# A change to a kernel

A Trainium2 kernel in raw Bass. Each change is traced through the code before it is run; then its result is given, and at the end why.

## The inputs

From the reference program:

~~~python
kernel_name = 'mk_gnn_preln_d2_gnn_r64_96c50f'
~~~

The reference program's inputs, by name, type and shape:

~~~text
x: float32 [50000, 128]
src: int32 [12500]
dst: int32 [12500]
edge_attr_128: float32 [12500, 128]
edge_weight1: float32 [12500, 1]
L0_gnn_W_in: float32 [128, 128]
L0_gnn_b_in: float32 [128]
L0_gnn_Wq: float32 [2, 128, 128]
L0_gnn_bq: float32 [2, 128]
L0_gnn_Wk: float32 [2, 128, 128]
L0_gnn_bk: float32 [2, 128]
L0_gnn_Wv: float32 [2, 128, 128]
L0_gnn_bv: float32 [2, 128]
L0_gnn_We: float32 [2, 1, 128]
L0_gnn_Wskip: float32 [2, 128, 128]
L0_gnn_bskip: float32 [2, 128]
L0_gnn_Wbeta: float32 [2, 384, 1]
L0_gnn_bn_gamma: float32 [2, 128]
L0_gnn_bn_beta: float32 [2, 128]
L1_gnn_u: float32 [64, 128]
L1_gnn_W1a: float32 [256, 256]
L1_gnn_b1a: float32 [256]
L1_gnn_W1b: float32 [256, 128]
L1_gnn_b1b: float32 [128]
L1_gnn_W2a: float32 [384, 256]
L1_gnn_b2a: float32 [256]
L1_gnn_W2b: float32 [256, 128]
L1_gnn_b2b: float32 [128]
~~~

## The kernel

This version passes the check below. Parts that the changes do not touch are left out, as marked.

~~~python
from collections import namedtuple
from contextlib import ExitStack, contextmanager
import concourse.bass as bass
from concourse import mybir
ALU = mybir.AluOpType
ACT = mybir.ActivationFunctionType
F32 = mybir.dt.float32
I32 = mybir.dt.int32
NODES, EDGES, D, HEADS, LAYERS = 50000, 12500, 128, 4, 2
HD = D // HEADS
TILE, TILES = 125, 4
CH = TILE * TILES
# ... lines 13 to 22 left out
def made(k):
    return k + AHEAD + 1
# ... lines 25 to 46 left out
def phase(nc, name, also=()):
# ... lines 48 to 56 left out
    with ExitStack() as ctx:
        yield Group(
            sb=lambda n, s, d=F32: ctx.enter_context(nc.sbuf_tensor(f"{name}_{n}", s, d)),
            ps=lambda n, s=(128, 512): ctx.enter_context(nc.psum_tensor(f"{name}_{n}", list(s), F32)),
# ... lines 61 to 68 left out
def hold(sp, seen, sem, value):
    sp.wait_ge(sem, value)
# ... lines 71 to 88 left out
def by_tile(ps):
    return ps[:, 0:CH].rearrange("f (j p) -> f j p", j=TILES)
def in_order(t, ordered):
    return t.rearrange("f (p j) -> f j p", j=TILES) if ordered else t.rearrange("f (j p) -> f j p", j=TILES)
def prepare(nc, a, w, scratch, early):
    with phase(nc, "prep") as ph, nc.Block() as block:
# ... lines 95 to 108 left out
        ps = ph.ps("small")
        psg = ph.ps("gate")
        n_loads = []
        @block.sync
        def _(sp):
# ... lines 114 to 117 left out
            for l in range(LAYERS):
                load(w.Wskip[:, l], a["L0_gnn_Wskip"][l])
            load(w2u[:], a["L1_gnn_W2a"][256:384])
            for l in range(LAYERS):
                load(w.Wq[:, l], a["L0_gnn_Wq"][l])
                load(w.Wk[:, l], a["L0_gnn_Wk"][l])
                load(w.Wv[:, l], a["L0_gnn_Wv"][l])
# ... lines 125 to 136 left out
        def _(act):
# ... lines 138 to 142 left out
            with nc.allow_non_contiguous_dma(reason="one word a partition"):
# ... lines 144 to 147 left out
                load(w.bskip[:], a["L0_gnn_bskip"].rearrange("l f -> f l"))
# ... lines 149 to 153 left out
                for name, t in (("bq", w.bq), ("bk", w.bk), ("bv", w.bv),
# ... lines 155 to 157 left out
                load(w.b1a[:], a["L1_gnn_b1a"].rearrange("(h f) -> f h", h=2))
                load(w.b1b[:], a["L1_gnn_b1b"].rearrange("(f o) -> f o", o=1))
            load(w.We[:], a["L0_gnn_We"].rearrange("l o f -> o l f"))
# ... lines 161 to 163 left out
        def _(pool):
            pool.memset(win[:], -1).then_inc(pool_made, 1)
            pool.memset(ones[:], 1.0).then_inc(ones_made, 1)
            pool.memset(w.ident[:], 0.0).then_inc(ones_made, 1)
            pool.memset(w.heads[:], 0.0).then_inc(ones_made, 1)
            pool.memset(w.blocks[:], 0.0).then_inc(ones_made, 1)
# ... lines 170 to 173 left out
            pool.affine_select(out=w.ident[:], in_=w.ident[:], compare_op=ALU.not_equal, fill=1.0, base=0,
# ... lines 175 to 177 left out
        def _(dve):
            n = 0
            def after(ins):
                nonlocal n
                n += 1
                ins.then_inc(dve_made, 1)
                dve.wait_ge(dve_made, n)
            dve.wait_ge(dst_loaded, 48)
            dve.tensor_tensor(cont[:], win[:, 1:CH + 2], win[:, 0:CH + 1], ALU.is_equal).then_inc(flags_made, 1)
            dve.wait_ge(loaded, all_loaded)
            dve.wait_ge(ones_made, 8)
            for h in range(HEADS):
                dve.memset(w.heads[h * HD:(h + 1) * HD, h * HD + 31:h * HD + 32], float(HD) ** -0.5)
                dve.memset(w.blocks[h * HD:(h + 1) * HD, h * HD:(h + 1) * HD], 1.0)
            for l in range(LAYERS):
                after(dve.tensor_tensor(gate_cols[:, l, 0:1], beta3[:, l, 0:1], beta3[:, l, 2:3], ALU.add))
                after(dve.tensor_tensor(gate_cols[:, l, 1:2], beta3[:, l, 1:2], beta3[:, l, 2:3], ALU.subtract))
                after(dve.tensor_scalar(w.gate_out[:, l], ones[:], gate_cols[:, l, 0:1], None, ALU.mult))
                after(dve.tensor_scalar(gate_x[:, l], ones[:], gate_cols[:, l, 1:2], None, ALU.mult))
            dve.wait_ge(pe_made, 1)
            after(dve.tensor_copy(wskipT[:].rearrange("p l f -> p (l f)"), ps[:, 0:LAYERS * D]))
# ... lines 199 to 205 stand in the diff
            after(dve.tensor_scalar(endi[:], lifted[:], float(NOWHERE), None, ALU.add))
            dve.sem_inc(dve_made, 99 - n)
        @block.tensor
        def _(pe):
            pe.wait_ge(loaded, all_loaded)
            pe.wait_ge(ones_made, 8)
            for l in range(LAYERS):
                last = pe.transpose(ps[:, l * D:(l + 1) * D], w.Wskip[:, l], w.ident[:])
            last.then_inc(pe_made, 1)
            pe.wait_ge(dve_made, 4 * LAYERS + 1)
            for l in range(LAYERS):
                pe.matmul(psg[:, l * D:(l + 1) * D], wskipT[:, l], gate_x[:, l], start=True, stop=True)
                pe.matmul(psg[:, LAYERS * D + l:LAYERS * D + l + 1], gate_x[:, l], w.bskip[:, l:l + 1], start=True, stop=True)
            for h in range(2):
                last = pe.matmul(psg[:, 300 + h:301 + h], w2u[:, h * 128:(h + 1) * 128], ucol[:], start=True, stop=True)
            last.then_inc(pe_made, 1)
def norm_stats(dve, x, st, stats_made):
    for j in range(x.shape[1]):
# ... lines 224 to 236 left out
def norm_relu(act, xn, x, rstd, nb, sem):
    for j in range(x.shape[1]):
        last = act.activation(xn[:, j], x[:, j], ACT.Relu, bias=nb[:, j:j + 1], scale=rstd[:, j:j + 1])
    last.then_inc(sem, 1)
def to_T(pe, ps, rows, ident, sem):
    for j in range(TILES):
        last = pe.transpose(ps[:, j * TILE:(j + 1) * TILE], rows[:, j], ident[0:TILE, 0:TILE])
    last.then_inc(sem, 1)
def to_rows(pe, ps, t, ident, ordered, sem):
    for j in range(TILES):
        last = pe.transpose(ps[0:TILE, j * D:(j + 1) * D], tile_cols(t, j, ordered), ident[:])
    last.then_inc(sem, 1)
def first_layer_in(nc, a, w, scratch, early, edge):
    U, X, DST, SRC, HALF = 6, 18, 4, 5, TILES // 2
    chunks = NCHUNK + 2 * ECHUNK
    rounds = chunks // U
    with phase(nc, "first", (early.written, early.flagged)) as ph:
# ... lines 254 to 260 left out
        h0, sig = ph.sb("h0", [128, 2, CH]), ph.sb("sig", [128, 2, CH])
        h1, y = ph.sb("h1", [128, DST, CH]), ph.sb("y", [128, SRC, CH])
        cont, ywn = ph.sb("cont", [128, 2, CH]), ph.sb("ywn", [128, CH])
        psT, psW, psX, psZ = ([ph.ps(f"{n}{s}") for s in range(2)] for n in ("psT", "psW", "psX", "psZ"))
# ... lines 265 to 268 left out
        names = "stats rstd nb xn xn2 xT h0 w_in h1 xz sig y ystats ywn"
# ... lines 270 to 275 left out
        def h1_of(k):
            q, r = k % U, k // U
            return h1[:, q] if q < DST else (edge.hd if q == DST else edge.hs)[:, r]
# ... lines 279 to 281 left out
        with nc.Block() as block:
            @block.sync
            def _(sp):
# ... lines 285 to 290 left out
                def load_index(k):
# ... lines 292 to 320 left out
                steps(chunks, [(-6, load_index), (0, load), (3, store_x), (11, load_flags), (17, store_h), (20, store_y)])
# ... lines 322 to 328 left out
            def _(pool):
# ... lines 330 to 344 left out
                steps(chunks, [(0, fetch)])
            @block.vector
            def _(dve):
                n = 0
                def after(ins):
                    nonlocal n
                    n += 1
                    ins.then_inc(root_step, 1)
                    dve.wait_ge(root_step, n)
# ... lines 354 to 382 left out
                def make_xn(k):
                    q, s = k % U, k // U % 2
                    dve.wait_ge(m.nb, made(k // U))
                    dve.wait_ge(m.xT, made(k - 2))
# ... lines 387 to 390 left out
                def make_y(k):
# ... lines 392 to 394 left out
                    dve.wait_ge(m.sig, kept(k))
                    dve.wait_ge(m.ystats, kept(k, U))
                    dve.wait_ge(y_stored[q], 16 * (k // U) + 16)
                    dve.scalar_tensor_tensor(out=y[:, q], in0=psX[k % 2][:, 0:CH], scalar=w.bskip[:, 0:1],
                                             in1=sig[:, k % 2], op0=ALU.add, op1=ALU.mult).then_inc(m.y, 1)
                def ystats(k):
# ... lines 401 to 403 left out
                    if q < DST:
                        dve.wait_ge(m.y, kept(k))
                        i = 4 * r + q
                        dve.bn_stats(w.ystats[:, i * 6:i * 6 + 6], y[:, q]).then_inc(m.ystats, 1)
# ... lines 408 to 410 left out
                    dve.wait_ge(m.ystats, kept(k, 1))
                    dve.scalar_tensor_tensor(out=ywn[:], in0=cont[:, r % 2], scalar=-1.0, in1=y[:, q], op0=ALU.add, op1=ALU.mult).then_inc(m.ywn, 1)
                    dve.wait_ge(m.ywn, made(r))
                    dve.bn_stats(w.wends[:, r * 6:r * 6 + 6], ywn[:]).then_inc(m.ystats, 1)
                steps(chunks, [(12, make_xn), (2, stats), (19, make_y), (20, ystats), (3, guess_root), (4, newton(0)), (5, newton(1)), (6, newton(2))])
            @block.tensor
            def _(pe):
                def turn(k):
# ... lines 419 to 421 left out
                    to_T(pe, psT[k % 2], xn[:, k % 2], w.ident, m.xT)
# ... lines 423 to 426 left out
                def skip(k):
# ... lines 428 to 433 left out
                    pe.matmul(psX[k % 2][:, 0:CH], w.Wskip[:, 0], h1_of(k), start=True, stop=True).then_inc(m.xz, 1)
                steps(chunks, [(13, turn), (15, first), (17, skip)])
            @block.scalar
            def _(act):
                def make_xn(k):
                    act.wait_ge(m.nb, made(k // U))
                    act.wait_ge(m.xT, made(k - 2))
                    q, s = k % U, k // U % 2
                    for j in range(HALF, TILES):
                        i = q * TILES + j
                        last = act.activation(xn[:, k % 2, j], x[:, k % X, j], ACT.Identity, bias=nb[:, s, i:i + 1], scale=rstd[:, s, i:i + 1])
                    last.then_inc(m.xn, 1)
                def make_h0(k):
                    act.wait_ge(m.xT, made(k))
# ... lines 448 to 452 left out
                def make_h1(k):
                    q = k % U
                    act.wait_ge(m.w_in, made(k))
                    if q < DST:
                        act.wait_ge(m.xz, kept(k, U))
# ... lines 458 to 460 left out
                    act.activation(h1_of(k), psW[k % 2][:, 0:CH], ACT.Relu, bias=w.b_in[:, 0:1]).then_inc(m.h1, 1)
                def make_sig(k):
                    if k % U == SRC:
                        return
                    act.wait_ge(m.xz, kept(k))
                    act.wait_ge(m.y, kept(k, 2))
                    act.activation(sig[:, k % 2], psZ[k % 2][:, 0:CH], ACT.Sigmoid, bias=w.gate_b[:, 0:1]).then_inc(m.sig, 1)
                steps(chunks, [(14, make_h0), (16, make_h1), (12, make_xn), (18, make_sig)])
def batch_norm_params(nc, w, l):
    with phase(nc, f"bn{l}") as ph, nc.Block() as block:
# ... lines 471 to 477 left out
        def _(dve):
            n = 0
            def after(ins):
                nonlocal n
                n += 1
                ins.then_inc(done, 1)
                dve.wait_ge(done, n)
            after(dve.bn_aggr(agg[:, 0], w.ystats[:]))
# ... lines 486 to 489 left out
            after(dve.tensor_tensor(tmp[:, 0:1], agg[:, 1, 0:1], agg[:, 2, 0:1], ALU.subtract))
            after(dve.scalar_tensor_tensor(out=tmp[:, 1:2], in0=tmp[:, 0:1], scalar=ratio, in1=agg[:, 0, 0:1], op0=ALU.mult, op1=ALU.add))
            after(dve.tensor_tensor(tmp[:, 2:3], sq[:, 2:3], sq[:, 1:2], ALU.subtract))
            after(dve.scalar_tensor_tensor(out=tmp[:, 3:4], in0=tmp[:, 2:3], scalar=ratio, in1=sq[:, 0:1], op0=ALU.mult, op1=ALU.add))
            after(dve.tensor_tensor(tmp[:, 4:5], tmp[:, 1:2], tmp[:, 1:2], ALU.mult))
            after(dve.tensor_tensor(tmp[:, 5:6], tmp[:, 3:4], tmp[:, 4:5], ALU.subtract))
# ... lines 496 to 500 left out
            after(dve.tensor_tensor(w.bn[:, 1:2], w.beta[:, l:l + 1], tmp[:, 6:7], ALU.subtract))
# ... lines 502 to 505 left out
def dense_second(nc, a, w, scratch, edge):
    U = 8
    with phase(nc, "second") as ph:
# ... lines 509 to 513 left out
        psR, psE, psXe, psZe = ph.ps("psR"), ph.ps("psE"), ph.ps("psXe"), ph.ps("psZe")
        psX = [ph.ps(f"psX{s}") for s in range(2)]
        psZ = [ph.ps(f"psZ{s}") for s in range(2)]
# ... lines 517 to 522 left out
        m = Group(**{n: ph.stage(n + "_made") for n in "si row bn h2 turned rows xz sig y ystats".split()})
        eyw, econt, eyb = (ph.sb(n, [128, 2, CH]) for n in ("eyw", "econt", "eyb"))
        eact = ph.sb("eact", [128, CH])
        hd, yd = edge.hd, edge.hs
        erows = ph.sb("erows", [TILE, 2, TILES, D])
        e_loaded, erows_stored = ph.loaded("e_loaded", 2), ph.stored("erows_stored", 2)
        e = Group(**{n: ph.stage(f"edge_{n}_made") for n in "yb bn bnw hn hw turned rows xz sig yw2 ywn ywstats init".split()})
# ... lines 530 to 536 left out
        with nc.Block() as block:
# ... lines 538 to 570 left out
            def _(act):
                def bn(k, q, r):
                    act.wait_ge(y_loaded[q // 2], 16 * r + 16)
                    act.activation(yin[:, q], yin[:, q], ACT.Relu, bias=w.bn[:, 1:2], scale=w.bn[:, 0:1]).then_inc(m.bn, 1)
# ... lines 575 to 579 left out
                def make_sig(k, q, r):
                    act.wait_ge(m.xz, made(k))
                    act.wait_ge(m.ystats, made(k - 8))
                    act.wait_ge(y_stored[k // 2 % 4], 16 * (k // 8) + 16)
                    act.activation(y[:, k % 8], psZ[q % 2][:, 0:CH], ACT.Sigmoid, bias=w.gate_b[:, 1:2]).then_inc(m.sig, 1)
                def edges_bn(c, s, r):
# ... lines 586 to 588 left out
                    act.activation(eact[:], eyb[:, s], ACT.Relu, bias=w.bn[:, 1:2], scale=w.bn[:, 0:1]).then_inc(e.bn, 1)
                    act.activation(eyw[:, s], eyw[:, s], ACT.Relu, bias=w.bn[:, 1:2], scale=w.bn[:, 0:1]).then_inc(e.bnw, 1)
                def edges_sig(c, s, r):
                    act.wait_ge(e.turned, made(c))
                    act.wait_ge(erows_stored[s], 32 * r + 16)
                    act.copy(flat(erows, s), psE[0:TILE]).then_inc(e.rows, 1)
                    act.wait_ge(e.xz, made(c))
                    act.activation(eyw[:, s], psZe[:, 0:CH], ACT.Sigmoid, bias=w.gate_b[:, 1:2]).then_inc(e.sig, 1)
# ... lines 597 to 607 left out
            def _(dve):
# ... lines 609 to 614 left out
                def make_h2(k, q, r):
                    dve.wait_ge(m.bn, made(k))
                    dve.wait_ge(h_loaded[q // 2], 16 * r + 16)
                    dve.wait_ge(m.xz, made(k - 4))
                    dve.wait_ge(m.turned, made(k - 4))
                    dve.tensor_tensor(h2[:, q % 4], yin[:, q], hin[:, q], ALU.add).then_inc(m.h2, 1)
                def make_y(k, q, r):
                    dve.wait_ge(m.sig, made(k))
                    dve.scalar_tensor_tensor(out=y[:, k % 8], in0=psX[q % 2][:, 0:CH], scalar=w.bskip[:, 1:2],
                                             in1=y[:, k % 8], op0=ALU.add, op1=ALU.mult).then_inc(m.y, 1)
                def ystats(k, q, r):
                    dve.wait_ge(m.y, made(k))
                    dve.bn_stats(w.ystats[:, k * 6:k * 6 + 6], y[:, k % 8]).then_inc(m.ystats, 1)
                def spread(c, s, r):
                    dve.wait_ge(e_loaded[s], 32 * r + 32)
                    dve.wait_ge(e.yb, made(c - 1))
                    dve.wait_ge(e.bn, made(c - 2))
                    dve.tensor_tensor_scan(eyb[:, s, ::-1], econt[:, s, ::-1], yd[:, at(c), ::-1], eyb[:, 1 - s, 0:1],
                                           ALU.mult, ALU.subtract).then_inc(e.yb, 1)
                def edges_h(c, s, r):
                    dve.wait_ge(e.bnw, made(c))
                    dve.tensor_tensor(eyw[:, s], eyw[:, s], hd[:, at(c)], ALU.add).then_inc(e.hw, 1)
                    dve.wait_ge(e.bn, made(c))
                    dve.wait_ge(e.hw, made(c))
                    dve.tensor_tensor(hd[:, at(c)], eact[:], hd[:, at(c)], ALU.add).then_inc(e.hn, 1)
                def edges_y(c, s, r):
                    dve.wait_ge(e.sig, made(c))
                    dve.scalar_tensor_tensor(out=eyw[:, s], in0=psXe[:, 0:CH], scalar=w.bskip[:, 1:2],
# ... lines 643 to 650 left out
                unrolled(NCHUNK, U, [(0, take_index), (3, take_row), (1, make_h2), (4, make_y), (5, ystats),
                                          (2, edges(spread)), (4, edges(edges_h)), (7, edges(edges_y))])
            @block.tensor
            def _(pe):
                def turn(k, q, r):
                    pe.wait_ge(m.rows, made(k - 1))
                    to_rows(pe, psR, h2[:, q % 4], w.ident, False, m.turned)
                def skip(k, q, r):
# ... lines 659 to 661 left out
                    pe.matmul(psX[q % 2][:, 0:CH], w.Wskip[:, 1], h2[:, q % 4], start=True, stop=True).then_inc(m.xz, 1)
                def turn_edges(c, s, r):
                    pe.wait_ge(e.hn, made(c))
                    pe.wait_ge(e.rows, made(c - 1))
                    to_rows(pe, psE, hd[:, at(c)], w.ident, True, e.turned)
# ... lines 667 to 669 left out
                    pe.matmul(psXe[:, 0:CH], w.Wskip[:, 1], eyw[:, s], start=True, stop=True).then_inc(e.xz, 1)
                unrolled(NCHUNK, U, [(2, skip), (2, turn), (5, edges(turn_edges))])
def dense_last(nc, a, w, scratch, out):
    U = 8
    with phase(nc, "last") as ph:
# ... lines 675 to 688 left out
        psR = [ph.ps(f"psR{s}") for s in range(2)]
        psT, psE = ph.ps("psT"), ph.ps("psE")
        psH = [ph.ps(f"psH{h}") for h in range(2)]
        psO = [ph.ps(f"psO{s}") for s in range(2)]
# ... lines 693 to 695 left out
        names = "bn xh turned x1 x1b stats sd rstd nb xn xT g hidden hid0 hid1 o_ps o"
# ... lines 697 to 707 left out
        with nc.Block() as block:
# ... lines 709 to 742 left out
            def _(act):
                def bn(k, q, r):
                    act.wait_ge(y_loaded[q // 2], 16 * r + 16)
                    act.wait_ge(m.turned, made(k - 2))
                    act.activation(act1[:, q % 2], yin[:, q], ACT.Relu, bias=w.bn[:, 1:2], scale=w.bn[:, 0:1]).then_inc(m.bn, 1)
                def deviation(k, q, r):
                    act.wait_ge(m.stats, made(k))
                    act.wait_ge(m.rstd, made(k - 4))
                    act.activation(sd[:, q % 4], st[:, q % 4, :, 2], ACT.Sqrt, bias=w.eps[0:TILE, 0:1], scale=1.0 / D).then_inc(m.sd, 1)
                def make_xn(k, q, r):
                    act.wait_ge(m.nb, made(k))
                    act.wait_ge(m.xT, made(k - 2))
                    norm_relu(act, xn[:, q % 2], x1[:, q], rstd[:, q % 4], nb[:, q % 4], m.xn)
                def make_g(k, q, r):
                    act.wait_ge(m.xT, made(k))
                    act.wait_ge(m.hidden, made(k - 2))
                    act.activation(g[:, q % 2], psT[:, 0:CH], ACT.Identity).then_inc(m.g, 1)
                def make_hid0(k, q, r):
                    act.wait_ge(m.hidden, made(k))
                    act.wait_ge(m.o_ps, made(k - 4))
                    act.activation(hid[:, q % 4, 0], psH[0][:, 0:CH], ACT.Relu, bias=w.b2u[:, 0:1]).then_inc(m.hid0, 1)
                def edges_bn(c, s, r):
                    act.wait_ge(e_loaded[s], 64 * r + 64)
                    act.wait_ge(e.h3, made(c - 2))
                    act.activation(eact[:, s], eyn[:, s], ACT.Relu, bias=w.bn[:, 1:2], scale=w.bn_neg[:]).then_inc(e.bn, 1)
# ... lines 768 to 780 left out
            def _(dve):
# ... lines 782 to 792 left out
                def bias(k, q, r):
# ... lines 794 to 813 left out
                def edges_rows(c, s, r):
                    dve.wait_ge(e.turned, made(c))
                    dve.wait_ge(e_stored[s], 32 * r + 16)
                    dve.tensor_tensor(flat(erows, s), psE[0:TILE], flat(exd, s), ALU.add).then_inc(e.rows, 1)
                unrolled(NCHUNK, U, [(4, edges(edges_h3)), (6, edges(edges_rows)), (9, make_hid1), (4, bias), (2, make_x1), (11, make_o), (2, stats)])
            @block.tensor
            def _(pe):
                def turn(k, q, r):
                    pe.wait_ge(m.bn, made(k))
                    pe.wait_ge(m.x1, made(k - 2))
                    to_rows(pe, psR[q % 2], act1[:, q % 2], w.ident, False, m.turned)
                def turn_back(k, q, r):
                    pe.wait_ge(m.xn, made(k))
                    pe.wait_ge(m.g, made(k - 1))
                    to_T(pe, psT, xn[:, q % 2], w.ident, m.xT)
# ... lines 829 to 844 left out
                def turn_edges(c, s, r):
                    pe.wait_ge(e.h3, made(c))
                    pe.wait_ge(e.rows, made(c - 1))
                    to_rows(pe, psE, eh3[:, s], w.ident, True, e.turned)
                unrolled(NCHUNK, U, [(5, edges(turn_edges)), (1, turn), (8, hidden), (6, turn_back), (10, output)])
# ... lines 850 to 861 left out
                                bounds_check=table.shape[0] - 1, oob_is_err=False).then_inc(sem, 16)
def scatter_ends(pool, seen, table, rows, index, sem):
    pool.sem_inc(seen, 1)
    for j in range(TILES):
        pool.indirect_dma_start(table, bass.IndirectOffsetOnAxis(index[:, j:j + 1], 0), rows[:, j], None,
                                bounds_check=table.shape[0] - 1, oob_is_err=False).then_inc(sem, 16)
def steps(n, stages):
    for t in range(min(0, min(lag for lag, _ in stages)), n + max(lag for lag, _ in stages)):
        for lag, stage in stages:
            if 0 <= t - lag < n:
                stage(t - lag)
def weight_row(a, k):
    return a["edge_weight1"][k * CH:(k + 1) * CH, :].rearrange("e o -> o e")
def compact_flags(scratch):
    t = scratch.ct[0:1, 0:CH + 1]
    return bass.AP(t.tensor, t.offset, [[CH, ECHUNK], [1, CH + 1]])
def run_row(table, col0):
    return table[0:1, bass.ds(col0, CH)].to_broadcast([128, CH])
def cont_window(scratch, col0):
# ... lines 881 to 886 stand in the diff
        qs, prod = ph.sb("qs", [128, 2, CH]), ph.sb("prod", [128, 2, CH])
        sel = ph.sb("sel", [128, C, 128])
        ind = ph.sb("ind", [128, 32])
        cont = ph.sb("cont", [128, CH + 1])
        apart = ph.sb("apart", [128, CH + 1])
        hflag, tflag, hmask, tmask = (ph.sb(n, [128, CH]) for n in ("hflag", "tflag", "hmask", "tmask"))
        fwd, bwd, run, ex, wt = (ph.sb(n, [128, CH]) for n in ("fwd", "bwd", "run", "ex", "wt"))
        tr, near, through, near_mask, through_mask, zmax, zsum = (
            ph.sb(n, [128, 2, 32]) for n in ("tr", "near", "through", "near_mask", "through_mask", "zmax", "zsum"))
        run_cont = ph.sb("run_cont", [128, U, CH + 1])
        vs, pv = qs, prod
        ewb = run_cont[:, :, 0:CH]
        o, sig, dx = (ph.sb(n, [128, 2, CH]) for n in ("o", "sig", "dx"))
        yd = edge.hs
# ... lines 901 to 907 stand in the diff
        idx = ph.sb("idx", [TILE, C, TILES], I32)
        idx_loaded, moved = ph.loaded("idx_loaded", U), ph.loaded("moved", U)
        if l == 0:
            er = ph.sb("er", [TILE, C, TILES, MAPW], I32)
# ... lines 912 to 918 stand in the diff
        LAST = C - 1
        with nc.Block() as block:
            @block.sync
            def _(sp):
                ph.start(sp)
                sp.wait_ge(made_first, 1)
                for h in range(HEADS):
                    sp.dma_start(cont[32 * h:32 * h + C], compact_flags(scratch)).then_inc(win_loaded, 16)
                def load_index(k):
                    q = k % U
                    if k >= U:
                        hold(sp, ph.seen, idx_loaded[q], 16 * (k // U))
                    sp.dma_start(idx[:, k], index_slot(scratch.src_row if l else scratch.end_index, k * CH)).then_inc(idx_loaded[q], 16)
                def store_hd(k):
                    sp.dma_start(cols_of(scratch.hdT, k * CH), hd[:, k]).then_inc(hd_stored, 16)
                def load_weights_wide(k):
                    q = k % U
                    hold(sp, ph.seen, m.kj, made(k - U))
                    sp.dma_start(ewb[:, q], weight_row(a, k).to_broadcast([128, CH])).then_inc(ewb_loaded[q], 16)
                def load_weight(k):
# ... lines 939 to 944 stand in the diff
                    if k < U:
                        hold(sp, ph.seen, m.kj, made(LAST))
                    sp.dma_start(run_cont[:, q], cont_window(scratch, k * CH)).then_inc(cont_loaded[q], 16)
# ... lines 948 to 958 stand in the diff
                    sp.wait_ge(hd_stored, 16 * C)
                    sp.wait_ge(yd_stored, 16 * C)
            @block.tensor
            def _(pe):
                def turn(k):
                    pe.wait_ge(moved[k % U], 16 * TILES * (k // U + 1))
                    pe.wait_ge(m.hs, made(k - 1))
                    to_T(pe, psT, rows[:, k % U], w.ident, m.xT)
                def query_key(k):
                    s = k % 2
                    if l == 1:
                        pe.wait_ge(m.hs, made(k))
                    pe.wait_ge(m.qs, made(k - 2))
                    pe.wait_ge(m.kj, made(k - 2))
                    pe.matmul(psQ[s][:, 0:CH], w.Wq[:, l], hd[:, k], start=True, stop=True)
                    pe.matmul(psK[s][:, 0:CH], w.Wk[:, l], hs[:, k], start=True, stop=True).then_inc(m.qk, 1)
                def score(k):
# ... lines 976 to 1002 stand in the diff
                if l == 0:
                    pool.iota(er[:], [[CH, C], [1, TILES], [0, MAPW]], base=NODES, channel_multiplier=TILES).then_inc(made_first, 1)
                    pool.wait_ge(made_first, 2)
                def fetch(k):
                    q = k % U
                    pool.wait_ge(idx_loaded[q], 16 * (k // U) + 16)
                    pool.wait_ge(m.xT, made(k - U))
                    gather(pool, ph.seen, rows[:, q], scratch.h2, idx[:, k], moved[q])
                def scatter(k):
                    q = k % U
                    pool.wait_ge(idx_loaded[q], 16 * (k // U) + 16)
                    scatter_ends(pool, ph.seen, scratch.node_map, er[:, k], idx[:, k], moved[q])
                steps(C, [(0, fetch if l else scatter)])
            @block.scalar
            def _(act):
                def source(k):
                    act.wait_ge(m.xT, made(k))
                    act.activation(by_edge(hs[:, k]), by_tile(psT), ACT.Identity).then_inc(m.hs, 1)
                def query(k):
                    act.wait_ge(m.qk, made(k))
                    act.wait_ge(m.prod, made(k - 2))
# ... lines 1024 to 1039 stand in the diff
                def after(ins):
                    nonlocal n
                    n += 1
                    ins.then_inc(compact, 1)
                    dve.wait_ge(compact, n)
                def product(k):
                    s = k % 2
                    dve.wait_ge(ewb_loaded[k % U], 16 * (k // U + 1))
                    dve.wait_ge(m.qk, made(k))
                    dve.scalar_tensor_tensor(out=kj[:, s], in0=ewb[:, k % U], scalar=w.We_col[:, l:l + 1], in1=psK[s][:, 0:CH],
                                             op0=ALU.mult, op1=ALU.add).then_inc(m.kj, 1)
                    dve.wait_ge(m.kj, made(k))
                    dve.wait_ge(m.qs, made(k))
                    dve.wait_ge(m.score, made(k - 2))
                    dve.scalar_tensor_tensor(out=prod[:, s], in0=kj[:, s], scalar=w.bk[:, l:l + 1], in1=qs[:, s],
                                             op0=ALU.add, op1=ALU.mult).then_inc(m.prod, 1)
                def across(values, z, keep, op):
                    after(dve.transpose(tr[:, 0], values[:, 0:32]))
                    after(dve.transpose(tr[:, 1], values[:, CH - 32:CH]))
# ... lines 1059 to 1065 left out
                def prepare(k):
# ... lines 1067 to 1093 left out
                    elif k == 9:
                        after(dve.tensor_tensor(ind[:], w.ident[:, 0:32], w.ident[:, 32:64], ALU.add))
                        after(dve.tensor_tensor(ind[:], ind[:], w.ident[:, 64:96], ALU.add))
                        after(dve.tensor_tensor(ind[:], ind[:], w.ident[:, 96:128], ALU.add))
                    elif 10 <= k < 15:
                        c = 5 * (k - 10)
                        after(dve.tensor_tensor(sel[:, c:c + 5], w.blocks[:].rearrange("p (o m) -> p o m", o=1).to_broadcast([128, 5, 128]),
# ... lines 1101 to 1112 left out
                steps(C, [(0, product), (0, prepare)] + [(0, count)] * l)
                score = psS[:, 0:CH]
                dve.wait_ge(m.score, made(LAST))
                if l == 1:
                    dve.wait_ge(rcnt_stored, 16)
                after(dve.tensor_tensor_scan(fwd[:], apart[:, 0:CH], score, -BIG, ALU.add, ALU.max))
                after(dve.tensor_tensor_scan(bwd[:, ::-1], apart[:, CH:0:-1], psS[:, CH - 1::-1], -BIG, ALU.add, ALU.max))
                after(dve.tensor_tensor(run[:], fwd[:], bwd[:], ALU.max))
                before, behind = across(run, zmax, through_mask, ALU.max)
                after(dve.scalar_tensor_tensor(out=run[:], in0=hmask[:], scalar=before, in1=run[:], op0=ALU.add, op1=ALU.max))
                after(dve.scalar_tensor_tensor(out=run[:], in0=tmask[:], scalar=behind, in1=run[:], op0=ALU.add, op1=ALU.max))
                dve.tensor_tensor(run[:], score, run[:], ALU.subtract).then_inc(shifted, 1)
                dve.wait_ge(exps_made, 1)
                after(dve.tensor_tensor_scan(fwd[:], cont[:, 0:CH], ex[:], 0.0, ALU.mult, ALU.add))
                after(dve.tensor_tensor_scan(bwd[:, ::-1], cont[:, CH:0:-1], ex[:, ::-1], 0.0, ALU.mult, ALU.add))
                after(dve.tensor_tensor(fwd[:], fwd[:], ex[:], ALU.subtract))
                after(dve.tensor_tensor(run[:], fwd[:], bwd[:], ALU.add))
                before, behind = across(run, zsum, through, ALU.add)
                after(dve.scalar_tensor_tensor(out=run[:], in0=hflag[:], scalar=before, in1=run[:], op0=ALU.mult, op1=ALU.add))
                after(dve.scalar_tensor_tensor(out=run[:], in0=tflag[:], scalar=behind, in1=run[:], op0=ALU.mult, op1=ALU.add))
                after(dve.reciprocal(bwd[:], run[:]))
                dve.tensor_tensor(wt[:], ex[:], bwd[:], ALU.mult).then_inc(m.weight, 1)
                def weigh(k):
# ... lines 1136 to 1145 stand in the diff
                    dve.tensor_tensor_scan(o[:, s], run_cont[:, q, 0:CH], pv[:, s], o[:, 1 - s, CH - 1:CH] if k else 0.0,
# ... lines 1147 to 1159 stand in the diff
                    dve.scalar_tensor_tensor(out=yd[:, k], in0=run_cont[:, q, 1:CH + 1], scalar=-1.0, in1=dx[:, s], op0=ALU.add, op1=ALU.mult).then_inc(m.yn, 1)
                    dve.wait_ge(m.yn, made(k))
                    dve.bn_stats(w.ends[:, k * 6:k * 6 + 6], yd[:, k]).then_inc(m.ystats, 1)
                steps(C, [(0, weigh), (0, total), (1, combine)])
def edge_last(nc, a, w, scratch, out):
    U = 4
    N2 = 2 * TILES
    with phase(nc, "elast") as ph:
        si, ends = (ph.sb(n, [TILE, U, TILES], I32) for n in ("si", "ends"))
        x = ph.sb("x", [TILE, U, N2, D])
        xb = ph.sb("xb", [TILE, U, TILES, D])
        ea = ph.sb("ea", [TILE, U, TILES, D])
        xn = ph.sb("xn", [TILE, 2, N2, D])
        st = ph.sb("st", [TILE, U, N2, 3])
        sd = ph.sb("sd", [TILE, U, N2])
        rstd, nb = ph.sb("rstd", [TILE, U, N2]), ph.sb("nb", [TILE, U, N2])
        g = ph.sb("g", [128, U, 2, CH])
        eT = ph.sb("eT", [128, 2, CH])
        cont, rcnt = ph.sb("cont", [128, U, CH]), ph.sb("rcnt", [128, U, CH])
# ... lines 1179 to 1182 left out
        psT = [ph.ps(f"psT{s}") for s in range(2)]
        psH = [ph.ps(f"psH{s}") for s in range(2)]
        psG = [ph.ps(f"psG{s}") for s in range(2)]
        psM, psO = ph.ps("psM"), ph.ps("psO")
# ... lines 1187 to 1189 left out
        names = ("xb stats sd rstd nb xn xT g eaT eT hid0 hid1 hidden psm msg tot mean "
# ... lines 1191 to 1193 left out
        with nc.Block() as block:
# ... lines 1195 to 1229 left out
            def _(dve):
# ... lines 1231 to 1237 left out
                def bias(k, q, r):
# ... lines 1239 to 1244 left out
                def half(k, q, r):
                    dve.wait_ge(m.hidden, made(k))
                    dve.wait_ge(m.psm, made(k - 2))
                    dve.tensor_scalar(hid[:, q % 2, 1], psH[1][:, 0:CH], w.b1a[:, 1:2], 0.0, ALU.add, ALU.max).then_inc(m.hid1, 1)
# ... lines 1249 to 1271 left out
                unrolled(ECHUNK, U, [(2, bias), (0, stats), (6, output), (3, add_bias), (4, total), (5, half2), (3, half)])
            @block.tensor
            def _(pe):
                def turn(k, q, r):
                    pe.wait_ge(m.xn, made(k))
                    pe.wait_ge(m.eT, made(k - 1))
                    for j in range(TILES):
                        for s in range(2):
                            last = pe.transpose(psT[s][:, j * TILE:(j + 1) * TILE], xn[:, q % 2, s * TILES + j], w.ident[0:TILE, 0:TILE])
                    last.then_inc(m.xT, 1)
# ... lines 1282 to 1296 left out
                def turn_attr(k, q, r):
                    pe.wait_ge(ea_loaded[q], 32 * r + 32)
                    pe.wait_ge(m.g, made(k))
                    for j in range(TILES):
                        last = pe.transpose(psT[0][:, j * TILE:(j + 1) * TILE], ea[:, q, j], w.ident[0:TILE, 0:TILE])
# ... lines 1302 to 1318 left out
                unrolled(ECHUNK, U, [(3, turn), (6, output), (4, message), (3, turn_attr), (5, hidden2), (3, hidden)])
            @block.scalar
            def _(act):
                def deviation(k, q, r):
                    act.wait_ge(m.stats, made(k))
                    act.wait_ge(m.rstd, made(k - U))
                    act.activation(sd[:, q], st[:, q, :, 2], ACT.Sqrt, bias=w.eps[0:TILE, 0:1], scale=1.0 / D).then_inc(m.sd, 1)
                def make_xn(k, q, r):
                    act.wait_ge(m.nb, made(k))
                    act.wait_ge(m.xT, made(k - 2))
                    norm_relu(act, xn[:, q % 2], x[:, q], rstd[:, q], nb[:, q], m.xn)
                def make_g(k, q, r):
                    act.wait_ge(m.xT, made(k))
                    act.wait_ge(m.hidden2, made(k - U))
                    act.activation(g[:, q, 0], psT[0][:, 0:CH], ACT.Identity)
                    act.activation(g[:, q, 1], psT[1][:, 0:CH], ACT.Identity).then_inc(m.g, 1)
                def make_msg(k, q, r):
                    act.wait_ge(m.psm, made(k))
                    act.wait_ge(m.tot, made(k - 2))
                    act.activation(by_edge(msg[:, q % 2]), by_tile(psM), ACT.Identity, bias=w.b1b[:, 0:1]).then_inc(m.msg, 1)
                def make_eT(k, q, r):
                    act.wait_ge(m.eaT, made(k))
                    act.wait_ge(m.hidden, made(k - 2))
                    act.activation(eT[:, q % 2], psT[0][:, 0:CH], ACT.Identity).then_inc(m.eT, 1)
                def half(k, q, r):
                    act.wait_ge(m.hidden, made(k))
                    act.wait_ge(m.psm, made(k - 2))
                    act.activation(hid[:, q % 2, 0], psH[0][:, 0:CH], ACT.Relu, bias=w.b1a[:, 0:1]).then_inc(m.hid0, 1)
                def half2(k, q, r):
                    act.wait_ge(m.hidden2, made(k))
                    act.wait_ge(m.o_ps, made(k - 2))
                    act.activation(hid2[:, q % 2, 0], psG[0][:, 0:CH], ACT.Relu, bias=w.b2u[:, 0:1]).then_inc(m.hid20, 1)
                unrolled(ECHUNK, U, [(3, make_g), (2, make_xn), (4, make_msg), (3, make_eT), (5, half2), (3, half), (1, deviation)])
def program(nc, a, out):
    dram = lambda n, s, d=F32: nc.dram_tensor(n, s, d, kind="Internal").ap()
    scratch = Group(
        ct=dram("ct", (1, EDGES + 1)), rcnt=dram("rcnt", (1, EDGES)), end_index=dram("end_index", (EDGES,), I32),
        node_map=dram("node_map", (NODES, MAPW), I32),
        src_row=dram("src_row", (EDGES,), I32),
        hT=dram("hT", (128, NODES)), yT=dram("yT", (128, NODES)),
        h2=dram("h2_rows", (NODES + EDGES, D)), x1=dram("x1_rows", (NODES + EDGES, D)),
        xd=dram("xd_rows", (EDGES, D)), x1d=dram("x1d_rows", (EDGES, D)),
        hdT=dram("hdT", (128, EDGES)), ydT=dram("ydT", (128, EDGES)),
        ywT=dram("ywT", (128, EDGES)))
    with ExitStack() as ctx:
        sb = lambda n, s, d=F32: ctx.enter_context(nc.sbuf_tensor(n, s, d))
        L = LAYERS
# ... lines 1366 to 1376 stand in the diff
            bn=sb("bn", [128, 2]), bn_neg=sb("bn_neg", [128, 1]))
        with ExitStack() as resident:
            kept = lambda n, s, d=F32: resident.enter_context(nc.sbuf_tensor(n, s, d))
            edge = Group(hd=kept("hd", [128, ECHUNK, CH]), hs=kept("hs", [128, ECHUNK, CH]))
            map_words = edge.hd[0:TILE, MAP0:ECHUNK].rearrange("p c e -> p (c e)")[:, 0:NODES // TILE * MAPW].bitcast(I32)
            with ExitStack() as opening:
                opened = lambda n, s, d: opening.enter_context(nc.sbuf_tensor(n, s, d))
                early = Group(cont=opened("flags", [ECHUNK, CH + 1], F32), endi=opened("endi", [ECHUNK, CH], I32),
                              ident_map=map_words.rearrange("p (n w) -> p n w", w=MAPW),
                              written=nc.alloc_semaphore("maps_written"), flagged=nc.alloc_semaphore("flags_written"))
                prepare(nc, a, w, scratch, early)
                first_layer_in(nc, a, w, scratch, early, edge)
            attention(nc, a, w, scratch, 0, edge)
            batch_norm_params(nc, w, 0)
            dense_second(nc, a, w, scratch, edge)
            attention(nc, a, w, scratch, 1, edge)
        batch_norm_params(nc, w, 1)
        dense_last(nc, a, w, scratch, out)
        edge_last(nc, a, w, scratch, out)
# ... lines 1396 to 1413 left out
~~~

## The check

Each version is built for the chip and then run in the instruction-level simulator with its race detector on. The run must end, and the outputs must be finite and agree with the reference within bounds. A version can fail by a data race, a semaphore race, a deadlock, NaN or inf, wrong values, a read of memory that it has not written, or a refusal by the build. The simulator fills memory that was never written with NaN and refuses most reads of bytes that still belong to an earlier tile.

## Change 1, to the kernel above

~~~diff
--- before.py
+++ after.py
@@ -199,7 +199,7 @@
             dve.wait_ge(pe_made, 2)
             after(dve.tensor_copy(w.gate_h[:].rearrange("p l f -> p (l f)"), psg[:, 0:LAYERS * D]))
             after(dve.tensor_copy(w.gate_b[:], psg[:, LAYERS * D:LAYERS * D + LAYERS]))
-            after(dve.tensor_scalar(w.gate_bh[:], w.gate_b[:], 0.5, None, ALU.mult))
+            after(dve.tensor_scalar(w.minus[:], w.ident[:], -1.0, None, ALU.mult))
             after(dve.tensor_tensor(w.b2u[:], psg[:, 300:302], b2a[:], ALU.add))
             after(dve.tensor_tensor(apart[:], win[:, 1:CH + 1], win[:, 2:CH + 2], ALU.not_equal))
             after(dve.scalar_tensor_tensor(out=lifted[:], in0=win[:, 1:CH + 1], scalar=float(-NOWHERE), in1=apart[:], op0=ALU.add, op1=ALU.mult))
@@ -881,6 +881,7 @@
     return scratch.ct[0:1, col0:col0 + CH + 1].to_broadcast([128, CH + 1])
 def attention(nc, a, w, scratch, l, edge):
     U, C = 4, ECHUNK
+    EARLY = C if l else 10
     with phase(nc, f"att{l}") as ph:
         hd, hs = edge.hd, edge.hs
         ew = ph.sb("ew", [1, U, CH])
@@ -901,7 +902,7 @@
         kj = dx
         bank = [ph.ps(f"bank{i}") for i in range(8)]
         psQ, psK, psS, psT = bank[0:2], bank[2:4], bank[4], bank[5]
-        psV, psB = bank[0:2], bank[2:4]
+        psV, psB, psE = bank[0:2], bank[2:4], bank[6:8]
         psX, psZ = [bank[4], bank[6]], [bank[5], bank[7]]
         ew_loaded, ewb_loaded, cont_loaded = (ph.loaded(n, U) for n in ("ew_loaded", "ewb_loaded", "cont_loaded"))
         win_loaded, made_first = ph.count("win_loaded"), ph.count("made_first")
@@ -912,7 +913,7 @@
         else:
             rows = ph.sb("rows", [TILE, U, TILES, D])
         hd_stored, yd_stored = ph.count("hd_stored"), ph.count("yd_stored")
-        names = "xT hs qk qs kj prod score weight spread v vs pv o xz gated sig dx gx y yn ystats"
+        names = "xT hs qk qs kj prod score weight spread v vs pv o xz gated xo sig dx gx y yn ystats"
         m = Group(**{n: ph.stage(n + "_made") for n in names.split()})
         compact, shifted, exps_made = (ph.count(n) for n in ("compact_step", "shifted", "exps_made"))
         counted, rcnt_stored = ph.count("counted"), ph.count("rcnt_stored")
@@ -939,6 +940,9 @@
                     q = k % U
                     hold(sp, ph.seen, m.v, made(k - U))
                     sp.dma_start(ew[:, q], weight_row(a, k)).then_inc(ew_loaded[q], 16)
+                def load_weight_rest(k):
+                    if l == 0 and k >= U:
+                        load_weight(k)
                 def load_cont(k):
                     q = k % U
                     hold(sp, ph.seen, m.yn, made(k - U))
@@ -948,11 +952,13 @@
                 def store_yd(k):
                     hold(sp, ph.seen, m.yn, made(k))
                     sp.dma_start(cols_of(scratch.ydT, k * CH), yd[:, k]).then_inc(yd_stored, 16)
-                steps(C, [(0, load_index), (0, load_weights_wide)] + [(0, store_hd)] * l)
+                steps(C, [(0, load_index), (0, load_weights_wide)] + [(0, store_hd), (0, load_weight)] * l)
+                if l == 0:
+                    steps(U, [(0, load_weight)])
                 if l == 1:
                     sp.wait_ge(counted, 1)
                     sp.dma_start(scratch.rcnt.rearrange("o (c e) -> (o c) e", e=CH), bwd[0:C]).then_inc(rcnt_stored, 16)
-                steps(C, [(0, load_weight), (0, load_cont)] + [(4, store_yd)] * l)
+                steps(C, [(0, load_weight_rest), (0, load_cont)] + [(4, store_yd)] * l)
                 for q in range(U):
                     sp.wait_ge(moved[q], 16 * TILES * len(range(q, C, U)))
                 if l == 1:
@@ -976,27 +982,39 @@
                     pe.wait_ge(m.prod, made(k))
                     pe.matmul(psS[:, 0:CH], w.heads[:, 31 - k:159 - k], prod[:, k % 2], start=(k == 0), stop=(k == LAST)).then_inc(m.score, 1)
                 def value(k):
+                    if EARLY <= k < EARLY + 2:
+                        pe.wait_ge(m.qs, made(LAST))
+                    ps = (psE if k < EARLY else psV)[k % 2]
+                    pe.wait_ge(ew_loaded[k % U], 16 * (k // U + 1))
+                    pe.wait_ge(m.vs, made(k - 2))
+                    pe.matmul(ps[:, 0:CH], w.Wv[:, l], hs[:, k], start=True, stop=False)
+                    pe.matmul(ps[:, 0:CH], w.We[:, l], ew[:, k % U], start=False, stop=True).then_inc(m.v, 1)
+                def late_value(k):
+                    if k >= EARLY:
+                        value(k)
+                def spread(k):
                     if k < 2:
                         pe.wait_ge(m.kj, made(LAST))
-                        pe.wait_ge(m.qs, made(LAST))
-                    pe.wait_ge(ew_loaded[k % U], 16 * (k // U + 1))
-                    pe.wait_ge(m.vs, made(k - 2))
-                    pe.matmul(psV[k % 2][:, 0:CH], w.Wv[:, l], hs[:, k], start=True, stop=False)
-                    pe.matmul(psV[k % 2][:, 0:CH], w.We[:, l], ew[:, k % U], start=False, stop=True).then_inc(m.v, 1)
-                def spread(k):
                     pe.wait_ge(m.weight, made(0))
                     pe.wait_ge(m.pv, made(k - 2))
                     pe.matmul(psB[k % 2][:, 0:CH], sel[:, k], wt[:], start=True, stop=True).then_inc(m.spread, 1)
                 def skip(k):
-                    pe.wait_ge(m.dx, made(k - 2))
-                    pe.wait_ge(m.sig, made(k - 2))
-                    pe.matmul(psX[k % 2][:, 0:CH], w.Wskip[:, l], hd[:, k], start=True, stop=True)
+                    if k < 2:
+                        pe.wait_ge(m.vs, made(EARLY - 1))
+                    pe.wait_ge(m.gx, made(k - 2))
+                    pe.matmul(psX[k % 2][:, 0:CH], w.Wskip[:, l], hd[:, k], start=True, stop=k >= EARLY)
                     pe.matmul(psZ[k % 2][:, 0:CH], w.gate_h[:, l], hd[:, k], start=True, stop=False).then_inc(m.xz, 1)
                 def gate(k):
                     pe.wait_ge(m.o, made(k))
                     pe.matmul(psZ[k % 2][:, 0:CH], w.gate_out[:, l], o[:, k % 2], start=False, stop=True).then_inc(m.gated, 1)
-                steps(C, [(0, turn)] * l + [(l, query_key), (l + 1, score)])
-                steps(C, [(0, value), (0, spread), (1, skip), (1, gate)])
+                    if k < EARLY:
+                        pe.matmul(psX[k % 2][:, 0:CH], w.minus[:], o[:, k % 2], start=False, stop=True).then_inc(m.xo, 1)
+                if l == 1:
+                    steps(C, [(0, turn), (1, query_key), (2, score), (1, value)])
+                else:
+                    steps(C, [(0, query_key), (1, score)])
+                    steps(EARLY, [(0, value)])
+                steps(C, [(0, late_value), (0, spread), (1, skip), (1, gate)])
             @block.gpsimd
             def _(pool):
                 pool.memset(cont[:], 0.0).then_inc(made_first, 1)
@@ -1024,16 +1042,29 @@
                     act.activation(qs[:, k % 2], psQ[k % 2][:, 0:CH], ACT.Identity, bias=w.bq[:, l:l + 1]).then_inc(m.qs, 1)
                 def value(k):
                     act.wait_ge(m.v, made(k))
+                    act.activation(hs[:, k], psE[k % 2][:, 0:CH], ACT.Identity, bias=w.bv[:, l:l + 1]).then_inc(m.vs, 1)
+                def late_value(k):
+                    if k < EARLY:
+                        return
+                    act.wait_ge(m.v, made(k))
                     act.wait_ge(m.pv, made(k - 2))
                     act.activation(vs[:, k % 2], psV[k % 2][:, 0:CH], ACT.Identity, bias=w.bv[:, l:l + 1]).then_inc(m.vs, 1)
                 def gate(k):
                     act.wait_ge(m.gated, made(k))
                     act.wait_ge(m.gx, made(k - 2))
                     act.activation(sig[:, k % 2], psZ[k % 2][:, 0:CH], ACT.Sigmoid, bias=w.gate_b[:, l:l + 1]).then_inc(m.sig, 1)
-                steps(C, [(0, source)] * l + [(l, query)])
+                if l == 1:
+                    steps(C, [(0, source), (1, query), (1, value)])
+                else:
+                    steps(C, [(0, query)])
+                    for k in range(4):
+                        value(k)
                 act.wait_ge(shifted, 1)
                 act.activation(ex[:], run[:], ACT.Exp).then_inc(exps_made, 1)
-                steps(C, [(0, value), (1, gate)])
+                if l == 0:
+                    for k in range(4, EARLY):
+                        value(k)
+                steps(C, [(0, late_value), (1, gate)])
             @block.vector
             def _(dve):
                 n = 0
@@ -1136,10 +1167,12 @@
                     s = k % 2
                     dve.wait_ge(m.spread, made(k))
                     dve.wait_ge(m.vs, made(k))
-                    dve.tensor_tensor(pv[:, s], psB[s][:, 0:CH], vs[:, s], ALU.mult).then_inc(m.pv, 1)
+                    dve.tensor_tensor(pv[:, s], psB[s][:, 0:CH], hs[:, k] if k < EARLY else vs[:, s], ALU.mult).then_inc(m.pv, 1)
                 def total(k):
                     s, q = k % 2, k % U
                     dve.wait_ge(cont_loaded[q], 16 * (k // U + 1))
+                    if 0 <= k - 2 < EARLY:
+                        dve.wait_ge(m.xo, made(k - 2))
                     dve.wait_ge(m.gated, made(k - 2))
                     dve.wait_ge(m.pv, made(k))
                     dve.wait_ge(m.o, made(k - 1))
@@ -1147,13 +1180,19 @@
                                            ALU.mult, ALU.add).then_inc(m.o, 1)
                 def combine(k):
                     s, q = k % 2, k % U
-                    dve.wait_ge(m.xz, made(k))
-                    dve.wait_ge(m.o, made(k))
-                    dve.scalar_tensor_tensor(out=dx[:, s], in0=psX[s][:, 0:CH], scalar=w.bskip[:, l:l + 1], in1=o[:, s],
-                                             op0=ALU.add, op1=ALU.subtract).then_inc(m.dx, 1)
-                    dve.wait_ge(m.sig, made(k))
-                    dve.wait_ge(m.dx, made(k))
-                    dve.tensor_tensor(dx[:, s], sig[:, s], dx[:, s], ALU.mult).then_inc(m.gx, 1)
+                    if k < EARLY:
+                        dve.wait_ge(m.sig, made(k))
+                        dve.wait_ge(m.xo, made(k))
+                        dve.scalar_tensor_tensor(out=dx[:, s], in0=psX[s][:, 0:CH], scalar=w.bskip[:, l:l + 1], in1=sig[:, s],
+                                                 op0=ALU.add, op1=ALU.mult).then_inc(m.gx, 1)
+                    else:
+                        dve.wait_ge(m.xz, made(k))
+                        dve.wait_ge(m.o, made(k))
+                        dve.scalar_tensor_tensor(out=dx[:, s], in0=psX[s][:, 0:CH], scalar=w.bskip[:, l:l + 1], in1=o[:, s],
+                                                 op0=ALU.add, op1=ALU.subtract).then_inc(m.dx, 1)
+                        dve.wait_ge(m.sig, made(k))
+                        dve.wait_ge(m.dx, made(k - EARLY))
+                        dve.tensor_tensor(dx[:, s], sig[:, s], dx[:, s], ALU.mult).then_inc(m.gx, 1)
                     dve.wait_ge(m.gx, made(k))
                     dve.tensor_tensor(dx[:, s], dx[:, s], o[:, s], ALU.add).then_inc(m.y, 1)
                     dve.wait_ge(m.y, made(k))
@@ -1366,11 +1405,11 @@
         w = Group(
             W_in=sb("W_in", [128, D]), Wq=sb("Wq", [128, L, D]), Wk=sb("Wk", [128, L, D]), Wv=sb("Wv", [128, L, D]),
             Wskip=sb("Wskip", [128, L, D]), We=sb("We", [1, L, D]), We_col=sb("We_col", [128, L]), gate_h=sb("gate_h", [128, L, D]),
-            gate_out=sb("gate_out", [128, L, D]), heads=sb("heads", [128, D + 32]), blocks=sb("blocks", [128, D]), ident=sb("ident", [128, 128]),
+            gate_out=sb("gate_out", [128, L, D]), heads=sb("heads", [128, D + 32]), blocks=sb("blocks", [128, D]), ident=sb("ident", [128, 128]), minus=sb("minus", [128, 128]),
             W1a=sb("W1a", [128, 2, 256]), W1b=sb("W1b", [128, 2, D]), W2a=sb("W2a", [128, 2, 256]),
             W2b=sb("W2b", [128, 2, D]), b_in=sb("b_in", [128, 1]), bq=sb("bq", [128, L]), bk=sb("bk", [128, L]),
             bv=sb("bv", [128, L]), bskip=sb("bskip", [128, L]), gamma=sb("gamma", [128, L]), beta=sb("beta", [128, L]),
-            gate_b=sb("gate_b", [128, L]), gate_bh=sb("gate_bh", [128, L]), b1a=sb("b1a", [128, 2]),
+            gate_b=sb("gate_b", [128, L]), b1a=sb("b1a", [128, 2]),
             b1b=sb("b1b", [128, 1]), b2u=sb("b2u", [128, 2]), b2b=sb("b2b", [TILE, D]),
             power=sb("power", [128, 2 * TILES]), eps=sb("eps", [128, 2 * TILES]), two=sb("two", [128, 1]),
             ystats=sb("ystats", [128, 6 * NCHUNK]), ends=sb("ends", [128, 6 * ECHUNK]), wends=sb("wends", [128, 6 * ECHUNK]),
~~~

### Trace

1. The hunks, in order.
- prepare: the `w.gate_bh` write becomes `w.minus = -ident` on DVE.
- attention: `EARLY = C if l else 10`, so 10 in layer 0 and 25 in layer 1.
- `psE = bank[6:8]`, overlapping psX[1] and psZ[1].
- New stage `xo`.
- SP: `load_weight_rest`; layer 1 loads weights in the first pass, layer 0 loads k = 0..3 ahead.
- PE: `value` writes psE for k < EARLY; `late_value`, `spread`, `skip` and `gate` change waits; a `w.minus` matmul is added into psX.
- ACT: `value` writes `hs[:, k]`; `late_value` is new.
- DVE: `weigh` reads hs or vs, `total` waits on xo, `combine` has two arms.
- Group: `minus` (512 B a partition) in, `gate_bh` (8 B) out.

2. `w.minus`. `after(dve.tensor_scalar(w.minus[:], w.ident[:], -1.0, None, ALU.mult))` reads ident, which Pool builds. DVE has passed `dve.wait_ge(ones_made, 8)`, the same count PE waits on before transposing with ident. The number of `after` calls is unchanged, so `sem_inc(dve_made, 99 - n)` still tops up to 99. An SBUF fp32 source and destination are legal on VectorE. Is `gate_bh` still read in a printed line? None shows one; layer 1 and layer 0 sigmoids use `gate_b`.

3. PSUM sharing. psE takes banks 6 and 7, later psX[1] and psZ[1]. Does the first write of those later tenants wait for the ACT reads? `if k < 2: pe.wait_ge(m.vs, made(EARLY - 1))` in `skip` covers all ten (or 25) reads. Bank 4 (psS) is rewritten by skip(0), which PE reaches after spread(0) and its `m.weight` wait, and DVE's last psS read precedes the weight. The psE slots alternate on `pe.wait_ge(m.vs, made(k - 2))`.

4. Late values reuse psV, banks 0 and 1. For k = 10 and 11 `pe.wait_ge(m.qs, made(LAST))` orders them after ACT's psQ reads. Bank 2 and 3 reuse by spread keeps its kj wait. The psX accumulation opens with start=True, stop=False in `skip` and closes in `gate`; psZ is another bank, so neither start flag clears the other's bits. `combine` reads psX after `m.xo`, and `skip(k)` waits for gx(k-2), which follows both the psX read and sig.

5. Is `hs[:, k]` overwritten while still in use? ACT writes it after `m.v` made(k), whose two matmuls are the readers of hs[:, k] in that group. The key matmul on hs[:, k] sits earlier on PE, and matmuls start and complete in program order, so it is done. `weigh` waits `m.vs` before reading hs. In layer 1, `yd = edge.hs` is written by `combine(k)` after weigh(k) on DVE, through pv and o waits.

6. The o buffer: `total(k)` writes o[k%2], read by two PE matmuls of gate(k-2). The added `dve.wait_ge(m.xo, made(k - 2))` covers the second. At k = 12, k-2 = 10 is not below EARLY and only gated applies, which matches: gate(10) issues no xo matmul. `m.dx` counts only from k = 10, and `made(k - EARLY)` starts at made(0) there.

7. Layer 0, SP queue order. After the first pass SP runs `steps(U, [(0, load_weight)])`: k = 0..3, each meeting `hold(... m.v, made(k - U))` with negative k. ew_loaded[0..3] become 16. Then `steps(C, [(0, load_weight_rest), (0, load_cont)])` runs:
- t = 0..3: no weight, then load_cont(t), which holds on yn made(negative) and on kj made(24). Both are reachable.
- t = 4: load_weight(4) holds on m.v made(0), then load_cont(4) holds on `m.yn, made(k - U)` = made(0), the first real yn increment.
- t = 5: load_weight(5), which is queued behind that hold.
`hold` is `sp.wait_ge(sem, value)`, so it stops the SP stream.

8. Layer 0, PE. After queries and scores comes `steps(EARLY, [(0, value)])`, ten values before any `spread`. value(0..3) need ew_loaded[q] >= 16, which is met. value(4) needs ew_loaded[0] >= 32, given by load_weight(4): its hold on m.v made(0) passes after value(0). value(5) needs ew_loaded[1] >= 16 * (5 // 4 + 1) = 32. Only load_weight(1) has counted there, so it stands at 16. The missing 16 is from load_weight(5).

9. Can yn(0) arrive without value(5)? `m.yn` rises in `combine(0)`, after `m.gx` and `m.y`, and those need o(0), which needs pv(0). weigh(0) begins `dve.wait_ge(m.spread, made(0))`. spread(0) lies on PE after value(9), in the last `steps` call. So yn(0) waits for spread(0), that for value(5), that for load_weight(5), that for load_cont(4), and that for yn(0). The cycle is closed.

10. Does another queue supply load_weight(5)? The printed layer 0 code issues it only through `load_weight_rest`, on SP. Could the initial stage value satisfy made(0)? `made(k)` is `k + AHEAD + 1`, and DVE waits `m.yn, made(k)` straight after its own increment, so made(0) must stand for one increment. The old code escaped because value(k) and spread(k) alternated on PE, so yn(0) came before value(5).

11. ACT does not break it. It runs value(0..3), waits `shifted`, makes ex, runs value(4), then stops at `m.v` made(5). DVE finishes the softmax and stops at spread(0). Layer 1 has no such order, because all its weights load in the first pass, with no load_cont between; value(k) there needs only hs and ew.

12. Weighing. The memory and PSUM handovers checked close by named waits. The layer 0 cycle depends on no timing: SP is held at load_cont(4), PE at value(5), DVE at weigh(0), ACT at value(5). It is met in the first attention call on every schedule, ahead of any output. The forecast is a deadlock.

Verdict before the run: it deadlocks (chance of passing: 3 in 100).

### Result

The version deadlocked.

~~~text
DeadlockException: Deadlock detected!
simulate(): machine quiescent with 10 timeline(s) still parked — deadlock:
  Core 0: PE waits for SP, SP waits for DVE, DVE waits for PE.
  Core 0: PE is stuck at I-10126 (EventSemaphore, just before kernel.py:990): att0_ew_loaded1 (Sem104) is 16 and must be >= 32. SP I-9831 (DMACopy, kernel.py:942) would add 16, but comes 3 instructions after I-9827, where SP is stuck; 4 more instructions would add to it.
  Core 0: SP is stuck at I-9827 (EventSemaphore, just before kernel.py:951): att0_yn_made (Sem147) is 20 and must be >= 21. DVE I-11296 (TensorScalarPtr, kernel.py:1199) would add 1, but comes 13 instructions after I-11275, where DVE is stuck; 24 more instructions would add to it.
  Core 0: DVE is stuck at I-11275 (EventSemaphore, just before kernel.py:1170): att0_spread_made (Sem135) is 20 and must be >= 21. PE I-10148 (Matmult, kernel.py:1000) would add 1, but comes 16 instructions after I-10126, where PE is stuck; 24 more instructions would add to it.
  Core 0: ACT is stuck at I-10866 (Activation, kernel.py:1045): att0_v_made (Sem136) is 25 and must be 
~~~

## Trying a fix

Steps 7 to 9 found this cycle: PE's `att0_ew_loaded1` is 16 of 32, SP's `att0_yn_made` 20 of 21, DVE's `att0_spread_made` 20 of 21. ACT's line is cut. All ten weights for `steps(EARLY, [(0, value)])` must be queued before any `load_cont`.

~~~diff
--- before.py
+++ after.py
@@ -942,5 +942,5 @@
                     sp.dma_start(ew[:, q], weight_row(a, k)).then_inc(ew_loaded[q], 16)
                 def load_weight_rest(k):
-                    if l == 0 and k >= U:
+                    if l == 0 and k >= EARLY:
                         load_weight(k)
                 def load_cont(k):
@@ -955,5 +955,5 @@
                 steps(C, [(0, load_index), (0, load_weights_wide)] + [(0, store_hd), (0, load_weight)] * l)
                 if l == 0:
-                    steps(U, [(0, load_weight)])
+                    steps(EARLY, [(0, load_weight)])
                 if l == 1:
                     sp.wait_ge(counted, 1)
~~~

`load_weight(9)` now waits only for value(5), which needs vs(3), made before `shifted`. Afterwards `load_weight(k)` sits behind `load_cont(k - 1)`, which needs yn(k-5), reached by PE well before `late_value(k)`. The slot count is unchanged, each reload still waits for `m.v`. The risk is a fault the deadlock hid: a race in the new PSUM and `hs` sharing, or values from the `w.minus` accumulation. The printed waits cover these handovers. Chance of passing: 88 in 100.

The patched version passed the check.

The run confirms the cure in the simulator; the patched version was not run on a chip. The ten early values and their matmuls stay.

"before any `load_cont`" is too strong: load_cont(0..3) hold on no real yn, so only load_cont(4) and the ones after it had to follow. The patch puts those four behind load_weight(9) and so behind value(5), more order than needed, though `total(0)`, the first reader of what they load, already comes after value(9) through spread(0) and pv(0). The wording "yn(k-5), reached by PE" is also loose: DVE raises yn(k-5) in `combine(k - 5)`, and the last PE work that it needs, spread(k-4) and gate(k-5), lies four steps before `late_value(k)`. A smaller `EARLY` would shrink the change.

## Why change 1 failed

The rule is in the code, and the message confirms it: a wait stops everything later on its queue, and waits that form a ring never end. Before the change, PE's alternation of value and spread kept yn(0) ahead of value(5).

A chip would hang too: the Trainium skill's debugging page, Debugging Trainium Hangs, names an unsatisfiable set of semaphore waits as a cause of hangs.

The trace in hindsight. The forecast was right. Steps 7 to 9 decided it, and step 11's ACT stop at value(5) agrees with them.

Step 1 is false in saying that `gate` on PE changes waits: it keeps its one wait, `pe.wait_ge(m.o, made(k))`, and gains only the `w.minus` matmul. Step 5 is false in "whose two matmuls are the readers of hs[:, k]": one reads it, the other takes `ew[:, k % U]`. Step 11 is false in "needs only hs and ew": value(k) also has `pe.wait_ge(m.vs, made(k - 2))`.

The PSUM and o handovers of steps 3 to 6 past the stop were not run in the failing version; the patched version, which keeps those lines, settles them for the simulator only. Step 2's gate_bh check rested on printed lines alone.

To carry over. When a batch of work on one queue is moved ahead of a stage, list the loads that feed the whole batch and check that none sits on its issuing queue behind a wait that only the later stage can satisfy.
